# A change to a kernel

A Trainium2 kernel in raw Bass. Each change is traced through the code before it is run; then its result is given, and at the end why.

## The inputs

From the reference program:

~~~python
kernel_name = 'mk_decoder_postln_d4_seqx_r4_945b3a'
~~~

The reference program's inputs, by name, type and shape:

~~~text
x: float32 [16, 128, 256]
ctx_1024: float32 [16, 128, 256]
L0_attn_qkv_w: float32 [256, 768]
L0_attn_qkv_b: float32 [768]
L0_attn_out_w: float32 [256, 256]
L0_attn_out_b: float32 [256]
L0_attn_proj: float32 [16, 16, 64]
L0_xattn_Wq: float32 [256, 256]
L0_xattn_Wk: float32 [256, 256]
L0_xattn_Wv: float32 [256, 256]
L0_ffn_ln1_w: float32 [256]
L0_ffn_ln1_b: float32 [256]
L0_ffn_in_proj_w: float32 [768, 256]
L0_ffn_in_proj_b: float32 [768]
L0_ffn_out_proj_w: float32 [256, 256]
L0_ffn_out_proj_b: float32 [256]
L0_ffn_ln2_w: float32 [256]
L0_ffn_ln2_b: float32 [256]
L0_ffn_router_w: float32 [8, 256]
L0_ffn_w1: float32 [8, 256, 512]
L0_ffn_w2: float32 [8, 512, 256]
L1_attn_norm_w: float32 [256]
L1_attn_Wq: float32 [256, 256]
L1_attn_Wk: float32 [256, 128]
L1_attn_Wv: float32 [256, 128]
L1_attn_Wo: float32 [256, 256]
L1_attn_gate: float32 []
L1_attn_log_temperature: float32 []
L1_xattn_w: float32 [1, 1, 256]
L1_xattn_u: float32 [1, 1, 256]
L1_ffn_wr: float32 [256]
L1_ffn_br: float32 []
L1_ffn_W1: float32 [8, 256, 1024]
L1_ffn_b1: float32 [8, 1024]
L1_ffn_W2: float32 [8, 1024, 256]
L1_ffn_b2: float32 [8, 256]
L2_attn_qkv_w: float32 [256, 768]
L2_attn_c1: float32 []
L2_attn_c2: float32 []
L2_attn_conv1_w: float32 [4, 1, 3]
L2_attn_gn_g: float32 [4]
L2_attn_gn_b: float32 [4]
L2_attn_conv2_w: float32 [1, 4, 3]
L2_attn_conv2_b: float32 [1]
L2_attn_ch_w1: float32 [256, 64]
L2_attn_ch_b1: float32 [64]
L2_attn_ch_w2: float32 [64, 256]
L2_attn_ch_b2: float32 [256]
L2_attn_proj_w: float32 [256, 256]
L2_attn_proj_b: float32 [256]
L2_xattn_Wq: float32 [256, 256]
L2_xattn_bq: float32 [256]
L2_xattn_Wk: float32 [256, 256]
L2_xattn_bk: float32 [256]
L2_xattn_Wv: float32 [256, 256]
L2_xattn_bv: float32 [256]
L2_xattn_Wo: float32 [256, 256]
L2_xattn_bo: float32 [256]
L2_ffn_router_w: float32 [8, 256]
L2_ffn_router_bias: float32 [8]
L2_ffn_sw1: float32 [256, 512]
L2_ffn_sw3: float32 [256, 512]
L2_ffn_sw2: float32 [512, 256]
L2_ffn_ew1: float32 [8, 256, 256]
L2_ffn_ew2: float32 [8, 256, 256]
L3_attn_in_proj_w: float32 [1024, 256]
L3_attn_conv_w: float32 [512, 1, 4]
L3_attn_conv_b: float32 [512]
L3_attn_x_proj_w: float32 [544, 512]
L3_attn_dt_proj_w: float32 [512, 512]
L3_attn_dt_proj_b: float32 [512]
L3_attn_A_log: float32 [512, 16]
L3_attn_D: float32 [512]
L3_attn_out_proj_w: float32 [256, 512]
L3_ffn_k0: bool [512, 1024]
L3_ffn_k1: bool [1024, 1024]
L3_ffn_k2: bool [1024, 256]
L3_ffn_s0: float32 []
L3_ffn_s1: float32 []
L3_ffn_s2: float32 []
~~~

## The kernel

This version passes the check below. Parts that the changes do not touch are left out, as marked.

~~~python
from contextlib import ExitStack
import concourse.bass as bass
from concourse import mybir
F32 = mybir.dt.float32
BF16 = mybir.dt.bfloat16
F32R = mybir.dt.float32r
I32 = mybir.dt.int32
U8 = mybir.dt.uint8
ALU = mybir.AluOpType
ACT = mybir.ActivationFunctionType
AX_X = mybir.AxisListType.X
P = 128
NB = 4
D = 256
FT = D // P
T = NB * P
# ... lines 17 to 29 left out
TILE_COUNTS = {"l0_ffn_experts": tile_count("l0_ffn_experts", 2), "l1_ffn": tile_count("l1_ffn", 1),
               "l2_ffn": tile_count("l2_ffn", 2)}
# ... lines 32 to 35 left out
    def __init__(self, eng, sem):
        self.eng, self.sem, self.n = eng, sem, 0
    def step(self, ins):
        self.n += 1
        ins.then_inc(self.sem, 1)
    def settle(self):
        self.eng.wait_ge(self.sem, self.n)
# ... lines 43 to 45 left out
class Net:
    def __init__(self, nc, cx, mid, params, cols, consts):
        self.nc, self.cx, self.params, self.cols = nc, cx, params, cols
        def sb(name, shape, dt=F32):
            return cx.enter_context(nc.sbuf_tensor(name, shape, dt))
# ... lines 51 to 68 left out
        self.before = sb("earlier_expert", [P, EXPERTS * EXPERTS])
        self.earlier = sb("earlier_token", [P, P], BF16)
        self.ones = sb("all_ones", [P, P], BF16)
# ... lines 72 to 74 left out
        self.w_room = [sb(f"weights{i}", [P, n]) for i, n in enumerate(cols["room"])]
        self.mid = mid
        self.ctx_room = [mid.enter_context(nc.sbuf_tensor(f"ctx_tokens{i}", [P, NB, D], F32)) for i in range(2)]
# ... lines 78 to 83 left out
        for _ in range(n):
# ... lines 85 to 91 left out
    def scratch(self, sub):
        return lambda name, shape, dt=F32: sub.enter_context(
            self.nc.sbuf_tensor(f"{self.stage}{self.group}_{name}", shape, dt))
    def signals(self, n):
        assert n <= 70
        return self.pool[:n]
# ... lines 98 to 102 left out
        room, at = PLACES[sub]
# ... lines 104 to 112 left out
def transposes(pe, net, src, banks, done, src_ready=None, before=0):
# ... lines 114 to 120 left out
def project(pe, out, w, src, m, start=True, stop=True):
# ... lines 122 to 134 left out
class Finish:
    def __init__(self, net, signals, banks=(0, 1)):
        self.net, self.banks = net, banks
        self.var_ready, self.rstd_ready, self.x_ready, self.xT_in_psum = signals
    def run_dve(self, dve, chain, add, g=0):
        net, nc = self.net, self.net.nc
# ... lines 141 to 155 left out
    def run_act(self, act, g=0):
        net, nc = self.net, self.net.nc
        if g == 0:
            load_table(net, ACT.Sqrt)
        act.wait_ge(self.var_ready, g + 1)
        nc.scalar.activation(net.rstd[:], net.rvar[:], ACT.Sqrt).then_inc(self.rstd_ready, 1)
        if net.turn_next:
            act.wait_ge(self.xT_in_psum, 2 * g + 1)
            nc.scalar.copy(net.xT[:, 0, :], net.banks[self.banks[0]][:]).then_inc(net.xT_taken, 1)
    def run_pe(self, pe, g=0):
        net = self.net
# ... lines 167 to 170 left out
def load_table(net, func, bias=0.0):
    net.table_loads += 1
    at = net.table_loads % 8
# ... lines 174 to 187 left out
    chain(stt(out=room, in0=room, scalar=-10.0 / 3.0, in1=room, op0=ALU.add, op1=ALU.mult))
    chain(stt(out=out, in0=room, scalar=5.0, in1=out, op0=ALU.add, op1=ALU.mult))
    chain(nc.vector.tensor_tensor(room, out, out, ALU.mult))
    chain(stt(out=room, in0=room, scalar=-27.0 / 1024.0, in1=of, op0=ALU.mult, op1=ALU.mult))
    chain(stt(out=out, in0=room, scalar=9.0 / 16.0, in1=out, op0=ALU.add, op1=ALU.mult))
class Norms:
    def __init__(self, net, sb, name, rstd_ready):
        self.net, self.rstd_ready = net, rstd_ready
        self.stats, self.mv = sb(name + "_stats", [P, SEQUENCES, 6]), sb(name + "_mean_var", [P, SEQUENCES, 2])
        self.var, self.rstd, self.room = (sb(name + n, [P, SEQUENCES]) for n in ("_var", "_rstd", "_room"))
    def take(self, chain, n, src):
# ... lines 199 to 212 left out
def slots_act(net, to, src, func, u, own, bias=None):
# ... lines 214 to 217 left out
class Ahead:
    GROUPS_AHEAD = 2
    PIECES = [("k", 0, 0), ("k", 0, 1), ("v", 0, 0), ("v", 0, 1), ("v", 1, 0), ("v", 1, 1), ("k", 1, 0), ("k", 1, 1)]
# ... lines 221 to 224 left out
    def __init__(self, net, sb, signals):
        self.net = net
# ... lines 227 to 232 left out
        net.stage = stage
        self.wq, self.wk, self.wv = (tiles(w[n], FT) for n in ("wq", "wk", "wv"))
    def values(self, g):
        return self.net.v1 if g == 0 else self.v
    def run_pool(self):
        nc = self.net.nc
        nc.gpsimd.memset(self.v[:, :, :, DH], 1.0).then_inc(self.ones_ready, 1)
        nc.gpsimd.memset(self.v[:, :, :, DH + 1:SLOT], 0.0).then_inc(self.ones_ready, 1)
    def run_pe(self, pe):
        net = self.net
# ... lines 243 to 256 left out
        net = self.net
# ... lines 258 to 283 left out
class Heads16:
    SIDE = (5, 6, 7)
    STEPS = SEQUENCES + 5
    def __init__(self, net, sub, signals, masked, scale, first, pieces, by_act, steps=STEPS, fill={}, ahead=None):
        self.STEPS, self.ahead = steps, ahead
        self.fill = fill
        self.net, self.masked, self.scale, self.first, self.pieces = net, masked, scale, first, pieces
# ... lines 291 to 300 left out
        sb = net.scratch(sub)
# ... lines 302 to 307 left out
        self.values = [net.v1, ahead.v if ahead else sb("values_and_one", [P, NB, NH, SLOT])]
# ... lines 309 to 316 left out
    def run_pool(self):
        nc, more = self.net.nc, self.values[1]
        nc.gpsimd.memset(more[:, :, :, DH], 1.0).then_inc(self.ones_ready, 1)
        nc.gpsimd.memset(more[:, :, :, DH + 1:SLOT], 0.0).then_inc(self.ones_ready, 1)
    def shift_at(self, t):
        return t * P + (t % 2) * SHIFT_ROW
    def take_slots(self, to, src, func, u, own, bias=None):
# ... lines 324 to 347 left out
    def run_pe(self, pe, work):
        net, done = self.net, 0
        def do(name):
            n = self.number[name]
            if n >= 3:
                self.wait_taken(pe, n - 3)
            net.keep_running(pe, self.bank(name), self.fill.get(name, 0))
            work(self.bank(name), *name).then_inc(self.filled, 1)
# ... lines 356 to 408 left out
    def run_act(self, act, take, rest=None):
        nc = self.net.nc
        def do(name):
            if self.by_act(name):
                act.wait_ge(self.filled, self.number[name] + 1)
                take(self.bank(name), *name).then_inc(self.taken_act, 1)
        for name in self.first:
            do(name)
        for k in range(self.STEPS):
# ... lines 418 to 427 left out
            if k < SEQUENCES:
# ... lines 429 to 431 left out
                nc.scalar.activation(self.probs[k % 2][:].rearrange("p r t q -> p r (t q)"), self.shifted,
                                     ACT.Exp, scale=self.scale).then_inc(self.exp_ready, 1)
    def run_dve(self, dve, chain, take, rest, between=None):
        net, nc = self.net, self.net.nc
        def do(name):
            if not self.by_act(name):
                dve.wait_ge(self.filled, self.number[name] + 1)
                take(self.bank(name), *name).then_inc(self.taken_dve, 1)
# ... lines 440 to 474 left out
    first = [("v", 0, 0), ("v", 0, 1)] if k == 0 else []
# ... lines 476 to 503 left out
PAD = P + 2
FIRST_UNITS = 4
class Wkv:
    UNITS, PIECES = GROUPS * FT, 4
    def __init__(self, net, sb):
        self.net = net
        self.decay, self.bonus = sb("decay", [P, FT]), sb("bonus", [P, FT])
        self.decays = sb("decays", [P, FT, NB * PAD])
        self.ek, self.ekv = sb("exp_k", [P, NB, PAD]), sb("exp_k_v", [P, NB, PAD])
        self.scans = sb("scans", [P, 4, NB, PAD])
        self.out = sb("quotient", [P, T])
    def begin(self, signals, first, end):
        self.consts_ready, self.zeros_ready, self.ek_ready, self.ekv_ready, self.scanned, self.used, self.out_ready = signals
        self.units = range(first, end)
        self.each = len(self.units) * self.PIECES // SEQUENCES
    def by_seq(self, ap):
        return ap.rearrange("p (b t) -> p b t", b=NB)
# ... lines 521 to 525 left out
    def run_sp(self, sp, n):
        g, f = divmod(n, FT)
        sp.wait_ge(self.out_ready, n - self.units[0] + 1)
        sp.dma_start(self.net.wkv[g][:, f * T:(f + 1) * T], self.out[:]).then_inc(self.net.wkv_stored, 16)
    def consts_act(self, w):
        nc = self.net.nc
        nc.scalar.activation(self.decay[:], w["w"], ACT.Exp).then_inc(self.consts_ready, 1)
        nc.scalar.activation(self.bonus[:], w["u"], ACT.Exp).then_inc(self.consts_ready, 1)
    def room(self, engine, n):
        if n > self.units[0]:
            engine.wait_ge(self.used, n - self.units[0])
        elif n == 0:
            engine.wait_ge(self.zeros_ready, 2)
    def exp_act(self, act, k):
        for n in self.from_step(k):
            g, f = divmod(n, FT)
            self.room(act, n)
            self.net.nc.scalar.activation(self.ek[:, :, 1:P + 1], self.by_seq(self.net.ctxT_all[:, g, f, :]),
                                          ACT.Exp).then_inc(self.ek_ready, 1)
    def zeros_pool(self):
        for buf in (self.ek, self.ekv):
            self.net.nc.gpsimd.memset(buf[:], 0.0).then_inc(self.zeros_ready, 1)
    def product_pool(self, pool, k):
        for n in self.from_step(k):
            g, f = divmod(n, FT)
            pool.wait_ge(self.ek_ready, n - self.units[0] + 1)
            self.room(pool, n)
            self.net.nc.gpsimd.tensor_tensor(self.ekv[:, :, 1:P + 1], self.ek[:, :, 1:P + 1],
                                             self.by_seq(self.net.ctxT_all[:, g, f, :]),
                                             ALU.mult).then_inc(self.ekv_ready, 1)
    def consts_dve(self, dve, chain, w):
        dve.wait_ge(self.consts_ready, 2)
        for f in range(FT):
            chain(self.net.nc.vector.tensor_scalar(self.decays[:, f, :], w["inside"], self.decay[:, f:f + 1],
                                                   None, ALU.mult))
    def scan(self, n, src, k, back):
        data = src[:].rearrange("p b t -> p (b t)")
        mult = self.decays[:, n % FT, :]
        dst = self.scans[:, k, :, :].rearrange("p b t -> p (b t)")
        if back:
            data, mult, dst = data[:, ::-1], mult[:, ::-1], dst[:, ::-1]
        self.net.nc.vector.tensor_tensor_scan(dst, mult, data, 0.0, ALU.mult, ALU.add).then_inc(self.scanned, 1)
    def pieces_dve(self, dve, chain, k):
        for p in range(k * self.each, (k + 1) * self.each):
            n, i = divmod(p, self.PIECES)
            if n < len(self.units):
                self.piece_dve(dve, chain, self.units[n], i)
    def piece_dve(self, dve, chain, n, i):
        nc, f, at = self.net.nc, n % FT, n - self.units[0]
        if i == 0:
            dve.wait_ge(self.ekv_ready, at + 1)
# ... lines 577 to 581 left out
        elif i == 2:
            dve.wait_ge(self.scanned, 4 * (at + 1))
            for k, own in enumerate((self.ekv, self.ek)):
                total = self.scans[:, k, :, 0:P]
                chain.step(nc.vector.scalar_tensor_tensor(out=total, in0=own[:, :, 1:P + 1],
                                                          scalar=self.bonus[:, f:f + 1], in1=total,
                                                          op0=ALU.mult, op1=ALU.add))
            chain.settle()
            for k in range(2):
                total = self.scans[:, k, :, 0:P]
                chain.step(nc.vector.tensor_tensor(total, total, self.scans[:, 2 + k, :, 2:P + 2], ALU.add))
            chain.settle()
            nc.vector.engine_nop().then_inc(self.used, 1)
        else:
            if n:
                dve.wait_ge(self.net.wkv_stored, 16 * n)
            num, den = self.scans[:, 0, :, 0:P], self.scans[:, 1, :, 0:P]
# ... lines 599 to 604 stand in the diff
        self.filled, self.taken_act, self.taken_dve = signals
        self.number = {p: n for n, p in enumerate(order)}
        self.act_upto, self.dve_upto = [], []
        for p in order:
            self.act_upto.append((self.act_upto or [0])[-1] + by_act(p))
            self.dve_upto.append((self.dve_upto or [0])[-1] + (not by_act(p)))
# ... lines 611 to 624 left out
def l0_attn(net, prefetch):
# ... lines 626 to 631 left out
    STEPS = 2 * PAIRS + 7
# ... lines 633 to 637 left out
    def beside(k):
# ... lines 639 to 643 left out
    with ExitStack() as sub:
        sb = net.scratch(sub)
# ... lines 646 to 652 left out
        sig = net.signals(22)
# ... lines 654 to 657 left out
        wkv = net.wkv_sums
# ... lines 659 to 663 left out
        with nc.Block() as block:
            @block.sync
            def _(sp):
                prefetch(sp)
                zeroed = 0
                for n in wkv.units:
                    if zeroed < GROUPS:
                        net.zero_slots(sp, zeroed)
                        zeroed += 1
                    wkv.run_sp(sp, n)
# ... lines 674 to 778 left out
            def _(act):
# ... lines 780 to 799 left out
                for k in range(STEPS):
# ... lines 801 to 811 left out
                    for kind, i in beside(k):
                        if kind in "cx":
                            side.wait_filled(act, (kind, i))
                            dst = contextT[i % 2][:] if kind == "c" else net.xT_all[:, i // 2, :, pair_cols(i)]
                            nc.scalar.copy(dst, side.bank((kind, i)).rearrange("p (f n) -> p f n", f=FT)).then_inc(
# ... lines 817 to 873 left out
            def _(pool):
# ... lines 875 to 879 left out
                for k in range(STEPS):
                    wkv.product_pool(pool, k)
                    if k < SEQUENCES:
                        bias(k)
                    g, b = divmod(k - 7, NB)
# ... lines 885 to 888 left out
    net.end_sublayer()
def l0_xattn(net, prefetch):
    nc = net.nc
# ... lines 892 to 898 stand in the diff
                if n >= NB:
                    dve.wait_ge(added, n - NB + 1)
        heads = Heads(net, sub, sig[:14], False, DH ** -0.5, FIRST_PIECES, project_beside,
# ... lines 902 to 909 stand in the diff
            def _(sp):
                prefetch(sp)
# ... lines 912 to 921 stand in the diff
                pe.wait_ge(net.ready["l0_xattn"], 16)
                def work(out, kind, g, i):
                    if kind == "k":
                        return project(pe, out, wk, net.ctxT_all[:, g, :, :], i)
                    if kind == "q":
                        return project(pe, out, wq, net.xT_all[:, g, :, :], i)
                    for b in (2 * i, 2 * i + 1):
                        mm = project_tokens(pe, out[:, (b % 2) * D:(b % 2 + 1) * D], net.ctxT_all[:, g, :, :], b, wv)
                    return mm
                heads.run_pe(pe, work)
            @block.scalar
# ... lines 933 to 947 stand in the diff
                def take(src, kind, g, i):
                    return nc.vector.tensor_scalar(heads.v_heads(g, i),
# ... lines 950 to 956 stand in the diff
                        norms.take(chain, n, net.x_all[:, n, :])
                        if n % NB == NB - 1:
                            norms.root(chain, n // NB)
                dve.wait_ge(net.ready["l0_xattn"], 16)
                heads.run_dve(dve, chain, take, rest)
                dve.wait_ge(x_ready, last)
                for n in range(last, SEQUENCES):
                    norms.normalise(nc.vector, dve.wait_ge, n, net.x_all[:, n, :], net.x_all[:, n, :], x_ready)
            @block.gpsimd
# ... lines 966 to 972 stand in the diff
                    if n > NB:
                        norms.normalise(nc.gpsimd, pool.wait_ge, n - 5, net.x_all[:, n - 5, :],
                                        net.x_all[:, n - 5, :], x_ready)
# ... lines 976 to 978 left out
def l0_ffn_attention(net, prefetch):
# ... lines 980 to 982 left out
    with ExitStack() as sub:
        sig = net.signals(26)
        h_root, h_ready, xb_ready, x1_ready, base_ready, rstd_ready, x_ready, dve_steps = sig[14:22]
        shifted_ready, weighed = sig[22:24]
        router = tiles(net.weights("l0_ffn_experts")["router"], FT)
# ... lines 988 to 995 left out
        first = [("h", 0, 0), ("h", 0, 1)] + FIRST_PIECES + [("h", 1, 0), ("h", 1, 1)]
        heads = Heads16(net, sub, sig[:14], True, DH ** -0.5, first, pieces,
                        lambda name: name[0] in "kq" or name[0] in "hcx" and name[2] == 0, ROUTED_STEPS)
        sb = net.scratch(sub)
        mx, total = sb("logit_max", [P, SEQUENCES]), sb("exp_sum", [P, SEQUENCES])
# ... lines 1001 to 1003 left out
        before, after = Norms(net, sb, "h", h_root), Norms(net, sb, "x", rstd_ready)
# ... lines 1005 to 1007 left out
        with nc.Block() as block:
            @block.sync
            def _(sp):
                prefetch(sp)
                sp.wait_ge(table_ready, 1)
                load_first_tiles(sp, net, "l0_ffn_experts")
            @block.tensor
            def _(pe):
# ... lines 1016 to 1020 left out
                def work(out, kind, g, i):
# ... lines 1022 to 1034 left out
                    if kind == "logits":
                        if g == 0:
                            pe.wait_ge(net.ready["l0_ffn_experts"], 16)
# ... lines 1038 to 1052 left out
            def _(act):
                load_table(net, ACT.Exp)
                act.wait_ge(net.ready["l0_ffn_attention"], 16)
                def take(src, kind, g, i):
# ... lines 1057 to 1065 left out
                def rest(k):
                    for g in routed_in(k - 1, "shift"):
                        act.wait_ge(shifted_ready, g + 1)
                        nc.scalar.activation(prob[:], prob[:], ACT.Exp).then_inc(weighed, 1)
                heads.run_act(act, take, rest)
            @block.vector
            def _(dve):
                chain = Chain(dve, dve_steps)
                def take(src, kind, g, i):
# ... lines 1075 to 1112 left out
                def place(g):
                    heads.wait_taken(dve, heads.number["count", g, 0])
                    route.slots_dve(chain, of_group(g))
                    if g == GROUPS - 1:
                        route.table_dve(chain)
                        nc.vector.engine_nop().then_inc(table_ready, 1)
# ... lines 1119 to 1123 left out
                def rest(k):
# ... lines 1125 to 1129 left out
                    if b == 2 and 1 <= g <= GROUPS:
                        dve.wait_ge(heads.taken_dve, heads.dve_upto[heads.number["y", g - 1, 1]])
                        nc.vector.engine_nop().then_inc(x1_ready, 1)
# ... lines 1133 to 1192 left out
def ranks_dve(net, chain, key, greater, equal):
# ... lines 1194 to 1196 left out
    own = key.unsqueeze(3).broadcast_to(shape)
# ... lines 1198 to 1212 left out
class Routing:
    def __init__(self, net, sb, name, top_k):
        self.net, self.top_k, self.cols = net, top_k, EXPERT_COLS[name]
# ... lines 1216 to 1230 left out
        self.expert, self.first, self.row = (sb(n, [P, self.tiles]) for n in ("tile_expert", "tile_first", "tile_row"))
# ... lines 1232 to 1235 left out
    def begin(self, signals):
        self.mask_ready, self.slots_ready = signals
        self.rounds = {}
# ... lines 1239 to 1248 left out
    def count_pe(self, pe, bank, of):
        pe.wait_ge(self.mask_ready, self.round(of))
        m, ones, r = of.stop - of.start, self.net.ones[:], self.round(of)
# ... lines 1252 to 1255 left out
        out, before = from_tile(self.sofar[:, r - 1, :], 0)
        pe.matmul(out, ones, before, start=True, stop=False)
# ... lines 1258 to 1262 left out
    def take_dve(self, bank, of):
        nc, m = self.net.nc, of.stop - of.start
        ins = nc.vector.tensor_tensor(self.rank[:, of, :],
# ... lines 1266 to 1295 left out
        net, nc = self.net, self.net.nc
# ... lines 1297 to 1319 left out
        net, nc = self.net, self.net.nc
# ... lines 1321 to 1332 left out
    room = net.xT_all[:].rearrange("p g f t -> p (g f t)")
# ... lines 1334 to 1342 left out
def load_first_tiles(sp, net, name):
    route, params, cols = net.routing, net.params[name + "_experts"], EXPERT_COLS[name]
    rooms = first_weights(net, name)
# ... lines 1346 to 1349 left out
    at = place_of(0)
# ... lines 1351 to 1359 left out
    for t, room in enumerate(first_rows(net, name)):
        sp.dma_start(room, net.slots_dram[bass.ds(at_row[t], route.tile), :].rearrange(
            "(j p) d -> p j d", p=P)).then_inc(net.rows_ahead[t], 16)
    if biases is None:
        at = place_of(1)
        sp.dma_start(rooms[1][0], params[:, bass.ds(at, n)]).then_inc(net.behind_rows, 16)
    else:
        sp.dma_start(both[:, n // 2:], params[:, n // 2:][:, bass.ds(at, n // 2)]).then_inc(net.behind_rows, 16)
class Sparse:
    XT, HIDDEN, OUT = (0, 1), (2, 3, 4, 7), (5, 6)
    def __init__(self, net, sub, name, signals, routing, n_hidden, func, rooms, scale=None, bias=False):
        top_k = routing.top_k
        self.net, self.name, self.top_k, self.n, self.func = net, name, top_k, n_hidden, func
        self.rooms, self.x_rooms, self.scale, self.bias = rooms, min(rooms, 4) if TILE_ROWS[name] > P else rooms, scale, bias
        self.tiles, self.tile = TILE_COUNTS[name], TILE_ROWS[name]
        self.first, self.rows_ahead = first_weights(net, name), first_rows(net, name)
# ... lines 1376 to 1382 left out
        at = 10 + self.y_rooms
# ... lines 1384 to 1390 left out
        sb = net.scratch(sub)
        self.xt = [sb(f"tile_x{i}", [P, self.blocks, D]) for i in range(self.x_rooms)]
        room = sb("tile_weights", [P, rooms * self.cols])
# ... lines 1394 to 1401 left out
        room, both = self.w[self.room_of(t)], 2 * self.n * D
# ... lines 1403 to 1419 left out
    def run_sp(self, sp, at_tile={}):
        net = self.net
# ... lines 1422 to 1429 left out
        def load_w(t):
            if t < len(self.first):
                return
            if t >= len(self.first) + self.rooms:
                sp.wait_ge(self.out_in_psum, t - self.rooms + 1)
                if self.bias:
                    sp.wait_ge(self.out_ready, t - self.rooms + 1)
# ... lines 1437 to 1447 left out
        for t in range(self.tiles):
# ... lines 1449 to 1451 left out
            sp.wait_ge(self.out_ready, t + 1)
# ... lines 1453 to 1459 left out
    def run_pe(self, pe):
        net, units = self.net, self.n // self.per_bank
# ... lines 1462 to 1475 left out
        def hidden(t):
# ... lines 1477 to 1482 left out
            else:
                pe.wait_ge(self.w_loaded[self.room_of(t)], 16 * ((t - len(self.first)) // self.rooms + 1))
# ... lines 1485 to 1492 left out
        def out(t):
            pe.wait_ge(self.hidden_ready, units * (t + 1))
            if t >= 2:
                pe.wait_ge(self.out_ready, t - 1)
# ... lines 1497 to 1511 left out
    def run_act(self, act):
        net, units, per = self.net, self.n // self.per_bank, self.per_bank
        for t in range(self.tiles):
            for u in range(units):
                unit = t * units + u
                act.wait_ge(self.hidden_in_psum, unit + 1)
                bank = net.banks[self.HIDDEN[unit % len(self.HIDDEN)]]
                if self.bias:
                    for i, m in enumerate(range(per * u, per * (u + 1))):
                        ins = net.nc.scalar.activation(self.hidden[t % 2][:, m, :],
                                                       bank[:, i * self.tile:(i + 1) * self.tile], self.func,
                                                       bias=self.b1(t, m))
                else:
                    ins = net.nc.scalar.activation(
# ... lines 1526 to 1532 stand in the diff
            bank = net.banks[self.XT[t % 2]]
            if self.scale is None:
                nc.vector.tensor_copy(self.xT[t % 2][:].rearrange("p f n -> p (f n)"),
# ... lines 1536 to 1539 left out
                                            self.scale[0][:, f:f + 1], self.scale[1][:, f:f + 1], ALU.mult,
                                            ALU.add).then_inc(self.xT_ready, 1)
        take_xT(0)
        take_xT(1)
# ... lines 1544 to 1549 stand in the diff
            if t >= self.y_rooms:
                dve.wait_ge(self.stored[t % self.y_rooms], 16 * (t // self.y_rooms))
            bank = net.banks[self.OUT[t % 2]][:, 0:self.blocks * D].rearrange("p (j d) -> p j d", j=self.blocks)
            if self.bias:
                ins = nc.vector.tensor_tensor(y, bank,
# ... lines 1555 to 1557 left out
            ins.then_inc(self.out_ready, 1)
class Arrival:
    def __init__(self, net, slot_no, weight, rows):
        self.net, self.slot_no, self.weight, self.rows = net, slot_no, weight, rows
        net.first_landed += 16 * len(slot_no)
        self.first_landed = net.first_landed
        for g in range(1, GROUPS):
            net.rows_landed[g] += 16 * NB * len(slot_no)
        self.landed = list(net.rows_landed)
    def run_pool(self, hold):
        net, nc = self.net, self.net.nc
# ... lines 1569 to 1589 left out
class Homes:
    def __init__(self, net):
        self.net = net
        room = net.ctx_room[1][:].rearrange("p b d -> p (b d)")
        self.slot_no = [room[:, k * SEQUENCES:(k + 1) * SEQUENCES].bitcast(I32) for k in range(2)]
        self.weight = [room[:, k * SEQUENCES:(k + 1) * SEQUENCES] for k in range(2, 4)]
        at = 4 * SEQUENCES
# ... lines 1597 to 1605 left out
        for k, src in enumerate(sources):
# ... lines 1607 to 1615 left out
    def take_dve(self, dve, chain, bank, done):
# ... lines 1617 to 1619 left out
        for k in range(2):
            chain.step(nc.vector.tensor_copy(self.slot_no[k], self.numbers[:, k * SEQUENCES:(k + 1) * SEQUENCES]))
            chain.step(nc.vector.tensor_copy(self.weight[k],
                                             bank[:, (k + 2) * SEQUENCES:(k + 3) * SEQUENCES]))
        chain.settle()
def l0_ffn_experts(net, prefetch):
# ... lines 1626 to 1650 stand in the diff
            def _(dve):
# ... lines 1652 to 1659 stand in the diff
class Turns:
    LN2, LN1, NEW, RMS = slice(0, 4), slice(4, 8), slice(8, 12), slice(12, 16)
    ORDER = [-4, -3] + list(range(GROUPS + 2))
    EPS_RMS = 1e-6
    def __init__(self, net, sb, rstd_ready):
        self.net, self.rstd_ready = net, rstd_ready
        rounds = len(self.ORDER)
        self.stats = sb("turn_stats", [P, rounds, 4 * NB, 6])
        self.mv = sb("turn_mean_var", [P, rounds, 4 * NB, 2])
        self.var, self.rstd, self.room, self.shift = (sb("turn_" + n, [P, rounds, 4 * NB])
                                                      for n in ("var", "rstd", "room", "shift"))
# ... lines 1671 to 1677 left out
    def take(self, chain, i, kind, b, src):
        chain.step(self.net.nc.vector.bn_stats(self.stats[:, self.ORDER.index(i), kind.start + b, :], src))
    def roots(self, chain, i):
# ... lines 1681 to 1695 left out
        chain(nc.vector.scalar_tensor_tensor(out=self.shift[:, r, of], in0=mean[:, of], scalar=-1.0,
                                             in1=self.rstd[:, r, of], op0=ALU.mult, op1=ALU.mult))
# ... lines 1698 to 1700 left out
        nc.vector.engine_nop().then_inc(self.rstd_ready, 1)
# ... lines 1702 to 1707 left out
def l1_attn(net, prefetch):
    nc = net.nc
    w = net.weights("l1_attn")
    wq, wkv, wo = (tiles(w[n], FT) for n in ("wq", "wkv", "wo"))
    with ExitStack() as sub:
        sb = net.scratch(sub)
        temp = sb("temperature", [P, 1])
        squares = sb("squares", [P, NB, 6, HD])
        length, inverse, room = (sb(n, [P, NB, 6]) for n in ("square_sum", "inverse_length", "root_room"))
# ... lines 1717 to 1747 left out
        with nc.Block() as block:
            @block.sync
            def _(sp):
                prefetch(sp)
                for g in range(GROUPS):
                    sp.wait_ge(qkv_in_psum, NB * (g + 1))
                    sp.wait_ge(net.wkv_stored, 16 * GROUPS * FT)
                    sp.dma_start(net.xT_all[:, g, :, :].rearrange("p f t -> p (f t)"),
                                 net.wkv[g]).then_inc(wkv_loaded[g], 16)
                sp.wait_ge(table_ready, 1)
                load_first_tiles(sp, net, "l1_ffn")
            @block.tensor
            def _(pe):
# ... lines 1761 to 1772 left out
                def qkv(g):
                    pe.wait_ge(hT_ready, 2 * (g + 1))
                    for b in range(NB):
# ... lines 1776 to 1779 left out
                        project_tokens(pe, bank[:, D:2 * D], net.xT_all[:, g, :, :], b, wkv).then_inc(qkv_in_psum, 1)
# ... lines 1781 to 1975 left out
            def _(dve):
# ... lines 1977 to 2034 left out
                def second(g):
# ... lines 2036 to 2129 left out
def l1_ffn(net, prefetch):
    nc = net.nc
    with ExitStack() as sub:
        experts = Sparse(net, sub, "l1_ffn", net.signals(24), net.routing, 8, ACT.Relu, rooms=4, bias=True)
        with nc.Block() as block:
            @block.sync
            def _(sp):
                experts.run_sp(sp, {8: prefetch, 14: lambda sp: net.load_weights(sp, "l2_xattn")})
                experts.wait_stored(sp)
            @block.tensor
            def _(pe):
                experts.run_pe(pe)
            @block.scalar
            def _(act):
                experts.run_act(act)
            @block.vector
            def _(dve):
                experts.run_dve(dve)
# ... lines 2148 to 2150 left out
def l2_attn(net, prefetch):
# ... lines 2152 to 2156 left out
    with ExitStack() as sub:
        sb = net.scratch(sub)
# ... lines 2159 to 2170 left out
        total = sb("exp_sum", [SEQUENCES, 1])
# ... lines 2172 to 2192 left out
            def _(sp):
                prefetch(sp)
# ... lines 2195 to 2212 left out
                def values(g):
                    for m in range(FT):
                        if g:
                            pe.wait_ge(vT_ready, NB * FT * (g - 1) + NB * (m + 1))
                        else:
                            pe.wait_ge(ahead.v_taken, 4)
                        project(pe, net.banks[V[m]][:], wv, net.xT_all[:, g, :, :], m).then_inc(v_in_psum, 1)
# ... lines 2220 to 2490 left out
        sig = net.signals(19)
        def made(kind, g, i):
            return g == 0 or kind in "kv" and g < Ahead.GROUPS_AHEAD
        xb_ready, rstd_ready, x_ready, dve_steps, rows_in_psum = sig[14:]
        heads = Heads16(net, sub, sig[:14], False, DH ** -0.5, [],
                        lambda k: output_beside(k) + [p for p in project_beside(k) if not made(*p)],
                        lambda name: name[0] in "kq" or name[0] in "cx" and name[2] == 0,
                        fill={("max", 15): 8}, ahead=net.ahead)
# ... lines 2499 to 2504 left out
            def _(sp):
                prefetch(sp)
# ... lines 2507 to 2582 left out
            def _(pool):
                pool.wait_ge(net.ready["l2_xattn"], 16)
                for g in range(GROUPS):
                    x = x_all[:, NB * g:NB * (g + 1), :]
                    nc.gpsimd.tensor_tensor(x, x, w["bo"].unsqueeze(1).broadcast_to([P, NB, D]),
                                            ALU.add).then_inc(xb_ready, 1)
                for n in range(last):
                    norms.normalise(nc.gpsimd, pool.wait_ge, n, x_all[:, n, :], x_all[:, n, :], x_ready)
# ... lines 2591 to 2624 left out
            def _(sp):
                prefetch(sp)
                sp.wait_ge(table_ready, 1)
                experts.run_sp(sp)
                experts.wait_stored(sp)
# ... lines 2630 to 2740 left out
            def _(pool):
                route.scatter_pool(pool, net.x_all, every)
    net.end_sublayer()
DI, STATES, TAPS = 512, 16, 4
# ... lines 2745 to 2810 left out
    def __init__(self, high, low):
        self.high, self.low = high, low
        self.each = (high, low)
def l3_decoder(net, prefetch):
# ... lines 2815 to 2842 left out
    with ExitStack() as sub:
# ... lines 2844 to 2896 left out
        def tile(layer, g, m):
            return 16 * g + m if layer == 0 else 16 * g + 8 + m
# ... lines 2899 to 2915 left out
        def by_seq(ap):
            return ap.rearrange("p (b t) -> p b t", b=NB)
# ... lines 2918 to 2929 left out
        with nc.Block() as block:
# ... lines 2931 to 3530 left out
            def _(pool):
# ... lines 3532 to 3538 left out
                def step(g, m):
                    pool.wait_ge(log_ready, g + 1)
                    pool.wait_ge(positive_ready, DT_ * g + m + 1)
                    if g:
                        pool.wait_ge(decay_ready, 2 * ((g - 1) * UNITS + STATES * (m // 2 + 1)))
                    tt(dt[:, m, :], ex[:, m, :], positive[:, m, :], ALU.add).then_inc(dt_ready, 1)
# ... lines 3545 to 3549 left out
                def rest(g, k):
                    pool.wait_ge(taken, number["bc", g, 0] + 1)
                    pool.wait_ge(part_ready, 2 * g + k + 1)
                    if k:
                        pool.wait_ge(rest_ready, 2 * g + 1)
                        pool.wait_ge(c_stored, 16 * (g + 1))
                    tt(bc_rest[1 - k], bc_rest[k], bc[g % 2][0:rows_, :] if k == 0 else part[:],
                       ALU.subtract).then_inc(rest_ready, 1)
# ... lines 3558 to 3681 left out
def decoder(nc, x, ctx, out, params, cols, consts):
    with ExitStack() as cx:
# ... lines 3684 to 3688 left out
        zeros_ready = cx.enter_context(nc.semaphore("zeros_ready"))
# ... lines 3690 to 3701 left out
        net.first_weights = cx.enter_context(nc.semaphore("first_tiles_weights"))
# ... lines 3703 to 3706 left out
        net.wkv_stored = cx.enter_context(nc.semaphore("wkv_stored"))
# ... lines 3708 to 3710 left out
        between = [nc.dram_tensor(f"stream{i}", x.shape, F32).ap() for i in range(2)]
        net.wkv = nc.dram_tensor("context_quotients", [GROUPS, P, FT * T], F32).ap()
# ... lines 3713 to 3751 left out
        def start():
            with nc.Block() as block:
                @block.sync
                def _(sp):
# ... lines 3756 to 3759 left out
                    for g in range(2, GROUPS):
                        sp.wait_ge(ctxT_in_psum, 2 * g - 2)
                        sp.dma_start(net.ctx_room[g % 2][:], ctx_g[g]).then_inc(net.ctx_ready[g % 2], 16)
# ... lines 3763 to 3773 left out
                def _(pool):
                    nc.gpsimd.memset(net.zeros[:], 0.0).then_inc(zeros_ready, 1)
                    for buf in net.negmax:
                        nc.gpsimd.memset(buf[:], 0.0)
                    nc.gpsimd.memset(net.v1[:], 0.0)
                    nc.gpsimd.drain()
                    nc.gpsimd.memset(net.v1[:, :, :, DH], 1.0)
# ... lines 3781 to 3793 left out
                def _(act):
                    for g in range(2):
                        act.dma_start(net.ctx_room[g][:], ctx_g[g]).then_inc(net.ctx_ready[g], 16)
# ... lines 3797 to 3804 left out
                def _(dve):
                    for g in range(GROUPS):
                        net.use(g)
                        at = 4 * (g % 2)
                        dve.wait_ge(ctxT_in_psum, 2 * g + 2)
                        nc.vector.tensor_copy(net.ctxT[:, 1, :], net.banks[at + 1][:]).then_inc(taken_dve, 1)
                        dve.wait_ge(xT_in_psum, 2 * g + 2)
                        nc.vector.tensor_copy(net.xT[:, 1, :], net.banks[at + 3][:]).then_inc(taken_dve, 1)
            net.end_sublayer()
        def run(names):
            for name in names:
# ... lines 3816 to 3818 left out
                def prefetch(sp):
# ... lines 3820 to 3827 left out
                    if following == "l3_xattn" and g == 0:
                        sp.dma_start(net.ctx_room[0][:], ctx_g[0]).then_inc(net.ctx_ready[0], 16)
# ... lines 3830 to 3836 left out
        def routing(scope, name, top_k):
            net.routing = Routing(net, lambda n, shape, dt=F32: scope.enter_context(
                nc.sbuf_tensor(f"{name}_route_{n}", shape, dt)), name, top_k)
        with ExitStack() as early:
# ... lines 3841 to 3846 left out
            with ExitStack() as first:
                net.wkv_sums = Wkv(net, lambda name, shape: first.enter_context(nc.sbuf_tensor(name, shape, F32)))
                run(SUBLAYERS[:2])
            with ExitStack() as first:
                net.normed_all = first.enter_context(nc.sbuf_tensor("normed", [P, SEQUENCES, D], F32))
# ... lines 3852 to 3860 left out
            def _(sp):
                sp.wait_ge(out_stored, 16 * GROUPS)
# ... lines 3863 to 3870 left out
def column(v):
    return v.reshape(-1, P).T
# ... lines 3873 to 3897 left out
def parameters(i):
# ... lines 3899 to 3903 left out
    out = {
        "l0_attn": [
            ("wqk", rows(i["L0_attn_qkv_w"][:, :2 * D])), ("wv", rows(i["L0_attn_qkv_w"][:, 2 * D:])),
            ("wo", rows(i["L0_attn_out_w"])), ("bqk", column(i["L0_attn_qkv_b"][:2 * D])),
            ("bv", spread(i["L0_attn_qkv_b"][2 * D:])), ("bo", spread(i["L0_attn_out_b"])),
            ("proj", proj.transpose(1, 0, 2).reshape(P, -1)),
            ("w", column(i["L1_xattn_w"].reshape(-1))), ("u", column(i["L1_xattn_u"].reshape(-1))),
            ("inside", np.tile(np.pad(np.ones(P, np.float32), 1), (P, NB)))],
        "l0_xattn": [
            ("wq", rows(side_by_side(i["L0_xattn_Wq"].T))), ("wk", rows(side_by_side(i["L0_xattn_Wk"].T))),
            ("wv", rows(i["L0_xattn_Wv"].T)),
            ("one_rows", column(slots(np.zeros(D, np.float32), 1.0))), ("own", own_rows())],
    }
    i0 = {k[len("L0_ffn_"):]: v for k, v in i.items() if k.startswith("L0_ffn_")}
    w0, b0 = i0["in_proj_w"], i0["in_proj_b"]
    out["l0_ffn_attention"] = [
        ("wq", rows(side_by_side(w0[:D].T))), ("wk", rows(side_by_side(w0[D:2 * D].T))), ("wv", rows(w0[2 * D:].T)),
        ("wo", rows(i0["out_proj_w"].T)), ("bq", column(slots(b0[:D]))), ("bk", column(slots(b0[D:2 * D], 1.0))), ("own", own_rows()),
        ("bv", spread(b0[2 * D:])), ("bo", spread(i0["out_proj_b"])),
# ... lines 3923 to 3929 stand in the diff
        ("wq", rows(wq)), ("wkv", rows(np.concatenate([i["L1_attn_Wk"], i["L1_attn_Wv"]], axis=1))),
        ("wo", rows(i["L1_attn_Wo"])), ("norm_w", column(i["L1_attn_norm_w"])),
        ("gate", spread(i["L1_attn_gate"])), ("log_temperature", spread(i["L1_attn_log_temperature"]))]
# ... lines 3933 to 3935 left out
    def down(a):
        full = np.zeros((P, a.shape[1]), np.float32)
# ... lines 3938 to 3973 left out
def kernel(**inputs):
# ... lines 3975 to 3981 left out
    def dram(name, a):
        a = np.ascontiguousarray(a)
        arrays[name] = a
        return nc.dram_tensor(name, a.shape, mybir.dt.from_np(a.dtype), kind="ExternalInput").ap()
    pieces = parameters(inputs)
    experts = expert_parameters(inputs)
# ... lines 3988 to 4012 left out
~~~

## The check

Each version is built for the chip and then run in the instruction-level simulator with its race detector on. The run must end, and the outputs must be finite and agree with the reference within bounds. A version can fail by a data race, a semaphore race, a deadlock, NaN or inf, wrong values, a read of memory that it has not written, or a refusal by the build. The simulator fills memory that was never written with NaN and refuses most reads of bytes that still belong to an earlier tile.

## Change 1, to the kernel above

~~~diff
--- before.py
+++ after.py
@@ -599,6 +599,98 @@
             chain(nc.vector.reciprocal(den, den))
             nc.vector.tensor_tensor(self.by_seq(self.out[:]), num, den, ALU.mult).then_inc(self.out_ready, 1)
             dve.wait_ge(self.out_ready, at + 1)
+class LateWkv:
+    PIECES = 8
+    def __init__(self, net, sb, signals, units):
+        self.net, self.units = net, units
+        (self.consts_ready, self.zeros_ready, self.ek_ready, self.ekv_ready, self.scanned, self.used,
+         self.out_ready) = signals
+        old = net.normed_all[:].rearrange("p s d -> p (s d)")
+        first, second = (room[:].rearrange("p b d -> p (b d)") for room in net.ctx_room)
+        self.rooms = old[:, 0:len(units) * NB * PAD].rearrange("p (u b t) -> p u b t", u=len(units), b=NB)
+        at = len(units) * NB * PAD
+        self.decays = old[:, at:at + FT * NB * PAD].rearrange("p (f n) -> p f n", f=FT)
+        at += FT * NB * PAD
+        self.ekv = old[:, at:at + NB * PAD].rearrange("p (b t) -> p b t", b=NB)
+        at += NB * PAD
+        self.decay, self.bonus = old[:, at:at + FT], old[:, at + FT:at + 2 * FT]
+        self.scans = [sb(f"scan{k}", [P, NB, PAD])[:] for k in range(3)]
+        self.scans.append(first[:, 0:NB * PAD].rearrange("p (b t) -> p b t", b=NB))
+        self.out = second[:, NB * D - T:]
+    def by_seq(self, ap):
+        return ap.rearrange("p (b t) -> p b t", b=NB)
+    def ek(self, at):
+        return self.rooms[:, at, :, :]
+    def values(self, n):
+        g, f = divmod(n, FT)
+        return self.by_seq(self.net.ctxT_all[:, g, f, :])
+    def exp_act(self, act, w):
+        nc = self.net.nc
+        act.wait_ge(self.net.ready["l0_ffn_experts"], 16)
+        nc.scalar.activation(self.decay, w["w"], ACT.Exp).then_inc(self.consts_ready, 1)
+        nc.scalar.activation(self.bonus, w["u"], ACT.Exp).then_inc(self.consts_ready, 1)
+        for at, n in enumerate(self.units):
+            nc.scalar.activation(self.ek(at)[:, :, 1:P + 1], self.values(n), ACT.Exp).then_inc(self.ek_ready, 1)
+    def run_pool(self, pool):
+        nc = self.net.nc
+        nc.gpsimd.memset(self.ekv, 0.0).then_inc(self.zeros_ready, 1)
+        nc.gpsimd.memset(self.rooms[:, :, :, 0:PAD:PAD - 1], 0.0).then_inc(self.zeros_ready, 1)
+        pool.wait_ge(self.zeros_ready, 2)
+        for at, n in enumerate(self.units):
+            pool.wait_ge(self.ek_ready, at + 1)
+            if at:
+                pool.wait_ge(self.used, at)
+            nc.gpsimd.tensor_tensor(self.ekv[:, :, 1:P + 1], self.ek(at)[:, :, 1:P + 1], self.values(n),
+                                    ALU.mult).then_inc(self.ekv_ready, 1)
+    def consts_dve(self, dve, chain, w):
+        dve.wait_ge(self.consts_ready, 2)
+        for f in range(FT):
+            chain(self.net.nc.vector.tensor_scalar(self.decays[:, f, :], w["inside"], self.decay[:, f:f + 1],
+                                                   None, ALU.mult))
+    def scan(self, n, src, k, back):
+        data = src.rearrange("p b t -> p (b t)")
+        mult = self.decays[:, n % FT, :]
+        dst = self.scans[k].rearrange("p b t -> p (b t)")
+        if back:
+            data, mult, dst = data[:, ::-1], mult[:, ::-1], dst[:, ::-1]
+        self.net.nc.vector.tensor_tensor_scan(dst, mult, data, 0.0, ALU.mult, ALU.add).then_inc(self.scanned, 1)
+    def piece_dve(self, dve, chain, p):
+        nc = self.net.nc
+        at, i = divmod(p, self.PIECES)
+        if at >= len(self.units):
+            return
+        n = self.units[at]
+        f, ek = n % FT, self.ek(at)
+        if i == 0:
+            dve.wait_ge(self.ekv_ready, at + 1)
+        if i < 4:
+            self.scan(n, ek if i % 2 else self.ekv, i, i >= 2)
+        elif i == 4:
+            dve.wait_ge(self.scanned, 4 * (at + 1))
+            for k, own in enumerate((self.ekv, ek)):
+                total = self.scans[k][:, :, 0:P]
+                chain.step(nc.vector.scalar_tensor_tensor(out=total, in0=own[:, :, 1:P + 1],
+                                                          scalar=self.bonus[:, f:f + 1], in1=total,
+                                                          op0=ALU.mult, op1=ALU.add))
+        elif i == 5:
+            chain.settle()
+            nc.vector.engine_nop().then_inc(self.used, 1)
+            for k in range(2):
+                total = self.scans[k][:, :, 0:P]
+                chain.step(nc.vector.tensor_tensor(total, total, self.scans[2 + k][:, :, 2:P + 2], ALU.add))
+        elif i == 6:
+            chain.settle()
+            chain.step(nc.vector.reciprocal(self.scans[1][:, 0:2, 0:P], self.scans[1][:, 0:2, 0:P]))
+        else:
+            chain(nc.vector.reciprocal(self.scans[1][:, 2:NB, 0:P], self.scans[1][:, 2:NB, 0:P]))
+            dve.wait_ge(self.net.wkv_stored, 16 * n)
+            nc.vector.tensor_tensor(self.by_seq(self.out), self.scans[0][:, :, 0:P], self.scans[1][:, :, 0:P],
+                                    ALU.mult).then_inc(self.out_ready, 1)
+            dve.wait_ge(self.out_ready, at + 1)
+    def store_sp(self, sp, at):
+        g, f = divmod(self.units[at], FT)
+        sp.wait_ge(self.out_ready, at + 1)
+        sp.dma_start(self.net.wkv[g][:, f * T:(f + 1) * T], self.out).then_inc(self.net.wkv_stored, 16)
 class Pieces:
     def __init__(self, net, banks, signals, order, by_act):
         self.net, self.banks, self.by_act = net, banks, by_act
@@ -892,7 +984,7 @@
     w = net.weights("l0_xattn")
     wq, wk, wv = (tiles(w[n], FT) for n in ("wq", "wk", "wv"))
     with ExitStack() as sub:
-        sig = net.signals(25)
+        sig = net.signals(18)
         added, rstd_ready, x_ready, dve_steps = sig[14:18]
         class Heads(Heads16):
             def free_context(self, dve, n):
@@ -902,8 +994,6 @@
                       lambda name: name[0] in "kq",
                       fill={("max", 12): 8, ("max", 14): 16, ("max", 15): 4})
         norms = Norms(net, net.scratch(sub), "x", rstd_ready)
-        wkv = net.wkv_sums
-        wkv.begin(sig[18:], FIRST_UNITS, wkv.UNITS)
         last = NB * (GROUPS - 1)
         with nc.Block() as block:
             @block.sync
@@ -912,10 +1002,7 @@
                 def store(g):
                     sp.wait_ge(x_ready, NB * (g + 1))
                     net.store_group(sp, g)
-                units = list(wkv.units)
                 for g in range(GROUPS):
-                    for n in units[:2] if g == 0 else units[g + 1:g + 2]:
-                        wkv.run_sp(sp, n)
                     store(g)
             @block.tensor
             def _(pe):
@@ -933,15 +1020,11 @@
             def _(act):
                 load_table(net, ACT.Exp)
                 act.wait_ge(net.ready["l0_xattn"], 16)
-                wkv.exp_act(act, 0)
                 def take(src, kind, g, i):
                     if kind == "k":
                         return heads.take_slots(heads.kT[g % 2], src, ACT.Relu, i, w["own"], w["one_rows"])
                     return heads.take_slots(heads.qT[g % 2], src, ACT.Relu, i, w["own"])
-                def rest(k):
-                    if k:
-                        wkv.exp_act(act, k)
-                heads.run_act(act, take, rest)
+                heads.run_act(act, take)
             @block.vector
             def _(dve):
                 chain = Chain(dve, dve_steps)
@@ -950,7 +1033,6 @@
                                                    src.rearrange("p (b h d) -> p b h d", b=2, h=NH),
                                                    0.0, None, ALU.max)
                 def rest(k):
-                    wkv.pieces_dve(dve, chain, k)
                     n = k - 2
                     if 0 <= n < SEQUENCES:
                         dve.wait_ge(added, n + 1)
@@ -966,7 +1048,6 @@
             def _(pool):
                 heads.run_pool()
                 for n in range(SEQUENCES):
-                    wkv.product_pool(pool, n)
                     pool.wait_ge(heads.context_ready, n + 1)
                     x = net.x_all[:, n, :]
                     nc.gpsimd.tensor_tensor(x, x, heads.context[:, n % NB, :], ALU.add).then_inc(added, 1)
@@ -1526,7 +1607,7 @@
                         self.hidden[t % 2][:, per * u:per * (u + 1), :].rearrange("p m n -> p (m n)"),
                         bank[:, 0:per * self.tile], self.func)
                 ins.then_inc(self.hidden_ready, 1)
-    def run_dve(self, dve):
+    def run_dve(self, dve, between=None):
         net, nc = self.net, self.net.nc
         def take_xT(t):
             dve.wait_ge(self.xT_in_psum, t + 1)
@@ -1544,6 +1625,8 @@
         for t in range(self.tiles):
             if t + 2 < self.tiles:
                 take_xT(t + 2)
+            if between:
+                between(t)
             dve.wait_ge(self.out_in_psum, t + 1)
             y = self.y[t % self.y_rooms]
             y = y if self.blocks == 1 else y[:]
@@ -1626,25 +1709,36 @@
     nc = net.nc
     w = net.weights("l0_ffn_experts")
     with ExitStack() as sub:
-        dve_steps, spread_ready, brought = net.signals(40)[37:]
+        dve_steps, spread_ready, brought, home = net.signals(41)[37:]
         experts = Sparse(net, sub, "l0_ffn_experts", net.signals(26), net.routing, 4, ACT.Gelu, rooms=6,
                          scale=(w["ln2_w"], w["ln2_b"]))
         homes, route = Homes(net), net.routing
+        late = LateWkv(net, net.scratch(sub), net.signals(48)[41:], range(FIRST_UNITS, Wkv.UNITS))
         BROUGHT = net.banks[experts.OUT[0]]
         beside = {5 + 3 * g: lambda sp, g=g: net.store_across(sp, g) for g in range(GROUPS)}
         beside[18], beside[24] = prefetch, net.load_groups
+        stores = {late.PIECES * (at + 1) + 2: at for at in range(len(late.units))}
+        def at_tile(t):
+            def do(sp):
+                if t in beside:
+                    beside[t](sp)
+                if t in stores:
+                    late.store_sp(sp, stores[t])
+            return do
         with nc.Block() as block:
             @block.sync
             def _(sp):
-                experts.run_sp(sp, beside)
+                experts.run_sp(sp, {t: at_tile(t) for t in [*beside, *stores]})
                 experts.wait_stored(sp)
+                sp.wait_ge(net.wkv_stored, 16 * Wkv.UNITS)
             @block.tensor
             def _(pe):
                 homes.bring_pe(pe, BROUGHT, spread_ready, brought)
-                pe.wait_ge(dve_steps, 8)
+                pe.wait_ge(home, 1)
                 experts.run_pe(pe)
             @block.scalar
             def _(act):
+                late.exp_act(act, w)
                 load_table(net, ACT.Gelu)
                 experts.run_act(act)
             @block.vector
@@ -1652,8 +1746,16 @@
                 chain = Chain(dve, dve_steps)
                 homes.spread_dve(chain, [a[:] for a in route.slot + route.weight], spread_ready)
                 homes.take_dve(dve, chain, BROUGHT, brought)
-                nc.vector.engine_nop().then_inc(dve_steps, 1)
-                experts.run_dve(dve)
+                nc.vector.engine_nop().then_inc(home, 1)
+                def between(t):
+                    if t == 0:
+                        late.consts_dve(dve, chain, w)
+                    else:
+                        late.piece_dve(dve, chain, t - 1)
+                experts.run_dve(dve, between)
+            @block.gpsimd
+            def _(pool):
+                late.run_pool(pool)
     net.homes = homes
     net.end_sublayer()
 Q_HEADS, KV_HEADS, HD = 4, 2, 64
@@ -3923,7 +4025,9 @@
         ("ln1_w", column(i0["ln1_w"])), ("ln1_b", column(i0["ln1_b"])),
         ("ln2_w", column(i0["ln2_w"])), ("ln2_b", column(i0["ln2_b"]))]
     out["l0_ffn_experts"] = [("router", rows(i0["router_w"].T)), ("ln2_w", column(i0["ln2_w"])),
-                             ("ln2_b", column(i0["ln2_b"]))]
+                             ("ln2_b", column(i0["ln2_b"])),
+                             ("w", column(i["L1_xattn_w"].reshape(-1))), ("u", column(i["L1_xattn_u"].reshape(-1))),
+                             ("inside", np.tile(np.pad(np.ones(P, np.float32), 1), (P, NB)))]
     order = [0, 2, 1, 3]
     wq = i["L1_attn_Wq"].reshape(D, Q_HEADS, HD)[:, order].reshape(D, D)
     out["l1_attn"] = [
~~~

### Trace

1. Hunks in order.
 - New class `LateWkv`: views into `normed_all` and both `ctx_room`s, three scratch scans, seven semaphores.
 - `l0_xattn`: `signals(25)` becomes 18, and its Wkv work on SP, ACT, DVE and Pool is removed.
 - `Sparse.run_dve`: optional `between(t)` hook.
 - `l0_ffn_experts`: new `home` semaphore, `late`, store hooks, a final SP wait, an ACT prologue and a Pool body.
 - Parameters: `w`, `u` and `inside` added to the `l0_ffn_experts` weights.

2. Views. `normed_all` is `[P, SEQUENCES, D]`. `UNITS` is GROUPS*FT; sixteen sequences in groups of four give GROUPS = 4, hence 8 units, and `range(4, 8)` is the late part. `PAD` is 130, so NB*PAD = 520. Rooms take 4*520 = 2080 columns, decays 1040 (to 3120), ekv 520 (to 3640), decay and bonus 4 (to 3644). The tensor has 4096 columns. `scans[3]` is columns 0..519 of `ctx_room[0]`, which has 1024; `out` is columns 512..1023 of `ctx_room[1]`. Homes holds columns from 0 there, 64 of them in the printed lines. Its further columns are left out. All views fit.

3. Does every padded element get written before a scan reads it? `memset(self.rooms[:, :, :, 0:PAD:PAD - 1]` covers columns 0 and 129 for all units and blocks. ACT writes 1..128 of each room, so the two engines touch different bytes. ekv is fully zeroed. Pool waits `zeros_ready, 2` before its first product, and DVE's scan waits `ekv_ready`, which follows that and `ek_ready`. Thus ek, its pads and ekv are all ordered before DVE. The Pool memset-to-product overlap is covered by the same wait.

4. ekv reuse. For unit 1 Pool waits `used, 1`. DVE increments it at piece 5, after piece 4 waited `scanned, 4` and `chain.settle()` covered the two `scalar_tensor_tensor`s. These six instructions are all readers of ekv for unit 0. For the last unit, at=3, Pool waits 3, given by unit 2's piece 5. Each ek room belongs to one unit, so ACT needs no room wait.

5. DVE read-after-write across pieces. The Trainium skill's Vector page says the drain does not make a same-engine read safe without a semaphore.
 - Piece 4 writes scans 0 and 1, settled at piece 5.
 - Piece 5 adds in scans 2 and 3, settled at piece 6.
 - Piece 6 steps a reciprocal over blocks 0:2; piece 7's `chain(...)` does blocks 2:4, and its other uses, as in `consts_dve`, need it to step and settle. One settle waits for the whole count `self.n`, so both halves are covered.
 - The quotient is followed by `dve.wait_ge(self.out_ready, at + 1)`, so unit 1's scan into scan 0 starts after it.
 - The decays use settled chains.

6. Does `chain.n` still match `dve_steps`? The old stray `engine_nop` on `dve_steps` would have left the semaphore one ahead of the chain, making later settles too weak. It now increments `home`, and PE waits `home, 1` instead of `dve_steps, 8`. Chain is the only remaining incrementer, and `take_dve` settles before that nop. The change is coherent.

7. Signals. `signals(41)[37:]` gives 37..40, four names; `signals(48)[41:]` gives 41..47, seven names; Sparse has 0..25. They are disjoint and below 70. In `l0_xattn`, indices 14..17 stay the four named signals and nothing remaining uses 18 and up.

8. Store ordering. Keys are 8*(at+1)+2 = 10, 18, 26, 34. Piece p runs at t = p+1, so unit 0 finishes at t=8, unit 1 at 16, unit 3 at 32. At tile 10 SP waits `out_ready, 1`, reached by DVE at t=8, which needs no store beyond tile 7. At t=16 DVE waits `wkv_stored` 16*5 = 80: `l0_attn` gave 64 and SP issued the next at tile 10. Is there a cycle? SP reaches tile 10 after `out_ready` for tile 9, and DVE passes tiles 8 and 9 without waiting on a late store. Unit 3 waits 112 at t=32, issued at tile 26. No cycle appears. At most one store is in flight on this semaphore, so the full count is meaningful. Key 18 occurs in both dictionaries and `do` serves both.

9. Does tile 34 exist? The body of `tile_count` is left out. The existing key 24 shows at least 25 tiles. With 2048 tokens, top 2, there are 4096 slots, 32 full tiles at 128 rows, plus one partial tile per extra expert; 35 needs only three extra. The line that sets the expert count is left out, but the input `L0_ffn_w1` of shape [8, 256, 512] gives eight. If the tile count were smaller than 35, SP would wait for 128 for ever; the printed lines do not show that.

10. Inputs. `exp_act` waits `ready["l0_ffn_experts"]`, then reads `w`, `u` and `ctxT_all` groups 2 and 3. Consts reach DVE through `consts_ready, 2` at t=0, and ACT does not depend on DVE for them. Placement of the enlarged weights is in left-out lines. ACT does Exp before `load_table(net, ACT.Gelu)`, one ordered table change.

11. Aliases. `normed_all` is written by ACT and Pool from the start of this sublayer; its older readers belong to `l0_ffn_attention`. Whether `store_across` or `load_groups` touches it is left out, as is `first_rows`. `scans[3]` is first written at t=4, after DVE waited `out_in_psum` through tile 3, so rows fetched ahead for the first tiles would already be consumed.

12. Removed blocks. The `l0_xattn` waits on `wkv_stored` guarded only Wkv's own buffers. The unit-3 store from `l0_attn` is still awaited by n=4's wait on 64. The old quotient bytes are not rewritten inside `l0_xattn`, where `wkv_sums` remains allocated. `l1_attn` still waits 128, and SP here waits 128 too.

13. Operands. Pool's ops use SBUF only; the memset has three free dims. Scratch grows by 3*2080 = 6240 bytes per partition; the total cannot be formed.

14. No printed line yields a failure. The riskiest new access is the reuse of `out` against its store, closed by `dve.wait_ge(self.net.wkv_stored, 16 * n)`. Remaining doubt lies in the alias owners, tile count and space. The forecast is a pass.

Verdict before the run: it passes the check (chance of passing: 66 in 100).

### Result

The version passed the check. It also gave the right result on a Trainium2 chip.

## Why change 1 passed

A near version failed with a data race:

~~~text
RaceCondition: Single-core race (core 0)
READ(l0_ffn_experts0_scan1) without proper synchronization with prior op WRITE(l0_ffn_experts0_scan1) which is DVE instruction #838, but this READ is only synchronized with DVE instructions through #837.
[cut]
~~~

From that version to this one:

~~~diff
--- before.py
+++ after.py
@@ -1710,5 +1710,5 @@
     w = net.weights("l0_ffn_experts")
     with ExitStack() as sub:
-        dve_steps, spread_ready, brought = net.signals(40)[37:]
+        dve_steps, spread_ready, brought, home = net.signals(41)[37:]
         experts = Sparse(net, sub, "l0_ffn_experts", net.signals(26), net.routing, 4, ACT.Gelu, rooms=6,
                          scale=(w["ln2_w"], w["ln2_b"]))
@@ -1735,5 +1735,5 @@
             def _(pe):
                 homes.bring_pe(pe, BROUGHT, spread_ready, brought)
-                pe.wait_ge(dve_steps, 8)
+                pe.wait_ge(home, 1)
                 experts.run_pe(pe)
             @block.scalar
@@ -1747,5 +1747,5 @@
                 homes.spread_dve(chain, [a[:] for a in route.slot + route.weight], spread_ready)
                 homes.take_dve(dve, chain, BROUGHT, brought)
-                nc.vector.engine_nop().then_inc(dve_steps, 1)
+                nc.vector.engine_nop().then_inc(home, 1)
                 def between(t):
                     if t == 0:
~~~

The place where it could most easily have broken is the count behind `settle()`. It waits for `self.n`, and only `step` raises `self.n`. An increment of `dve_steps` outside the chain puts the semaphore one ahead, so each settle can pass with the last step still in flight.

The version increments `home` instead: `nc.vector.engine_nop().then_inc(home, 1)`, and PE waits `home, 1`. The chain is then the only printed incrementer of `dve_steps` in this sublayer.

The near version kept the nop on `dve_steps`, and the new pieces use the chain after it. Its message says a read of `scan1` was ordered only through DVE #837 while #838 wrote it. The pair is likely piece 4's second `scalar_tensor_tensor`, the last step before piece 5's settle, and piece 5's add for `k = 1`; the message does not name the reader.

The kernel before the change carried the same nop, but printed no chain use after `take_dve` there, so the surplus harmed nothing.

The rule comes from the code's counters and the message. The Trainium skill's Vector page adds that the drain does not make a same-engine read-after-write safe. The near version on a chip: not run.

The trace in hindsight. The forecast was right. Step 6 decided it: it saw the surplus increment and that `home` removes it. Step 4 is false in "These six instructions are all readers of ekv for unit 0": `ek if i % 2 else self.ekv` gives ekv to scans 0 and 2, and only the `k = 0` `scalar_tensor_tensor` reads it, so three do. The ordering it concludes still holds.

Steps 9, 10, 11 and 13 rested partly on left-out lines, and step 9 assumed 128-row tiles. The pass settles in the simulator that all four stores run, since SP waits 128, that the build has space, and that the aliases do not race. Step 14 ranked `out` reuse as riskiest; the near run shows the settle count was the fragile place.

To carry over. When a change adds chained work after a point where a counted semaphore was also incremented by hand, check that every increment is in the counter its later waits use.
